# A change to a kernel

A Trainium2 kernel in Tile for eight cores. Each change is traced through the code before it is run; then its result is given, and at the end why.

## The inputs

From the reference program:

~~~python
kernel_name = 'mk_audio_tower_d1_tok_audfeat1024_r4_910d22'
~~~

The reference program's inputs, by name, type and shape, before any split over the cores:

~~~text
x: bfloat16 [32, 250, 256]
L0_tok_ln_gamma: bfloat16 [512]
L0_tok_ln_beta: bfloat16 [512]
L0_tok_W: bfloat16 [256, 512]
L0_tok_b: bfloat16 [256]
L0_attn_W_q: bfloat16 [256, 256]
L0_attn_W_k: bfloat16 [256, 256]
L0_attn_W_v: bfloat16 [256, 256]
L0_attn_b_q: bfloat16 [256]
L0_attn_b_k: bfloat16 [256]
L0_attn_b_v: bfloat16 [256]
L0_ffn_shared_up: bfloat16 [1024, 256]
L0_ffn_shared_gate: bfloat16 [1024, 256]
L0_ffn_shared_down: bfloat16 [256, 1024]
L0_ffn_routed_up: bfloat16 [7, 1024, 256]
L0_ffn_routed_gate: bfloat16 [7, 1024, 256]
L0_ffn_routed_down: bfloat16 [7, 256, 1024]
L0_ffn_router_w: bfloat16 [7, 256]
~~~

## The kernel

This version passes the check below.

~~~python
from concourse import bass, mybir
from concourse.dve_ops import TENSOR_TENSOR_REDUCE
from concourse.libnrt import PhysicalAddress, get_dma_mask_from_physical, logical_to_physical_core_id
from concourse.masks import make_identity
F32 = mybir.dt.float32
BF = mybir.dt.bfloat16
F16 = mybir.dt.float16
I32 = mybir.dt.int32
ACT = mybir.ActivationFunctionType
ALU = mybir.AluOpType
AX = mybir.AxisListType
CORES = ("core_a", "core_b", "hbm")
NB, T, D, FI, E, DFF = 4, 125, 256, 512, 7, 1024
TOK = NB * T
SL = 2 * TOK
GROUP = [list(range(8))]
GROUPS = [[7], [0, 1], [2, 3, 4], [5, 6]]
def input_shard_spec():
    return {
        "x": (CORES, None, None),
        "L0_ffn_shared_gate": (CORES, None),
        "L0_ffn_shared_up": (CORES, None),
        "L0_ffn_shared_down": (None, CORES),
        "L0_ffn_routed_gate": (None, CORES, None),
        "L0_ffn_routed_up": (None, CORES, None),
        "L0_ffn_routed_down": (None, None, CORES),
    }
def two(ap):
    return ap.rearrange("p (j t) -> p j t", j=2)
def kernel(tc, ins, outs):
    nc = tc.nc
    with (
        tc.sbuf_pool(name="const", bufs=1) as cp,
        tc.sbuf_pool(name="work", bufs=2) as wp,
        tc.psum_pool(name="psum", bufs=1) as pp,
    ):
        k = Kernel(tc, nc, ins, outs[0], cp, wp, pp)
        with tc.manual_schedule(engines={nc.tensor.engine, nc.scalar.engine, nc.vector.engine, nc.gpsimd.engine}):
            with tc.sbuf_pool(name="early", bufs=1) as ep:
                k.front(ep)
            with tc.sbuf_pool(name="late", bufs=1, reuse_waits="tile") as lp:
                k.ffn(lp)
class Kernel:
    def __init__(self, tc, nc, ins, out, cp, wp, pp):
        self.tc, self.nc, self.ins, self.out = tc, nc, ins, out
        self.cp, self.wp, self.pp = cp, wp, pp
    def bank(self, shape, dt, tag="g"):
        return self.pp.tile(shape, dt, name=tag, tag=tag, bufs=4 if tag == "g" else 2)
    def front(self, ep):
        nc, ins, cp, wp, tc = self.nc, self.ins, self.cp, self.wp, self.tc
        zero = ep.tile([128, 512], BF, name="zero")
        nc.vector.memset(zero[:], 0.0)
        xt = ep.tile([T, NB, FI], BF, name="xt")
        wtok = ep.tile([128, 2, FI], BF, name="wtok")
        xin = [ins["x"][b].rearrange("(t r) c -> t (r c)", r=2) for b in range(NB)]
        nc.scalar.preload_act_table_set("natural_log_exp_and_others")
        nc.scalar.dma_start(out=xt[:, 1, :], in_=xin[1])
        nc.scalar.dma_start(out=wtok[:], in_=ins["L0_tok_W"].rearrange("(k p) f -> p k f", p=128))
        for b in (0, 2, 3):
            nc.sync.dma_start(out=xt[:, b, :], in_=xin[b])
        gb = cp.tile([8, 128], BF, name="gb")
        rows = cp.tile([16, 128], BF, name="rows")
        nc.gpsimd.dma_start(out=gb[0:4, :], in_=ins["L0_tok_ln_gamma"].rearrange("(c p) -> c p", p=128))
        nc.gpsimd.dma_start(out=gb[4:8, :], in_=ins["L0_tok_ln_beta"].rearrange("(c p) -> c p", p=128))
        ident = self.ident = cp.tile([128, 128], BF, name="ident")
        make_identity(nc, ident[:])
        eps = cp.tile([128, 1], F32, name="eps")
        nc.gpsimd.memset(eps[:], 1e-5)
        ones = cp.tile([1, 128], BF, name="ones")
        nc.gpsimd.memset(ones[:], 1.0)
        btok = cp.tile([1, D], BF, name="btok")
        nc.gpsimd.dma_start(out=btok[:], in_=ins["L0_tok_b"].rearrange("(o d) -> o d", o=1))
        nc.gpsimd.dma_start(out=rows[0:2, :], in_=ins["L0_attn_b_q"].rearrange("(c p) -> c p", p=128))
        nc.gpsimd.dma_start(out=rows[2:16, :], in_=ins["L0_ffn_router_w"].rearrange("e (c p) -> (e c) p", p=128))
        bv = cp.tile([T, D], BF, name="bv")
        nc.gpsimd.dma_start(out=bv[:], in_=ins["L0_attn_b_v"].rearrange("(o d) -> o d", o=1).broadcast_to([T, D]))
        wq = ep.tile([128, 2, D], BF, name="wq")
        wk = ep.tile([128, 2, D], BF, name="wk")
        wv = ep.tile([128, 2, D], BF, name="wv")
        gn = ep.tile([128, 8, D], BF, name="gn")
        un = ep.tile([128, 8, D], BF, name="un")
        dn = ep.tile([128, 2, 8, 128], BF, name="dn")
        nc.sync.dma_start(out=gn[:, 7, :], in_=ins["L0_ffn_shared_gate"][:, :])
        nc.sync.dma_start(out=un[:, 7, :], in_=ins["L0_ffn_shared_up"][:, :])
        nc.sync.dma_start(out=dn[:, :, 7, :], in_=ins["L0_ffn_shared_down"].rearrange("(k p) f -> p k f", p=128))
        nc.sync.dma_start(out=wq[:], in_=ins["L0_attn_W_q"].rearrange("(k p) f -> p k f", p=128))
        nc.sync.dma_start(out=wk[:], in_=ins["L0_attn_W_k"].rearrange("(k p) f -> p k f", p=128))
        nc.sync.dma_start(out=wv[:], in_=ins["L0_attn_W_v"].rearrange("(k p) f -> p k f", p=128))
        for a, b in ((0, 2), (2, 7)):
            nc.sync.dma_start(out=gn[:, a:b, :], in_=ins["L0_ffn_routed_gate"][a:b].rearrange("e p h -> p e h"))
            nc.sync.dma_start(out=un[:, a:b, :], in_=ins["L0_ffn_routed_up"][a:b].rearrange("e p h -> p e h"))
            for k in range(2):
                nc.sync.dma_start(out=dn[:, k, a:b, :], in_=ins["L0_ffn_routed_down"][a:b, k * 128:(k + 1) * 128, :].rearrange("e p f -> p e f"))
        mine = self.mine = [ep.tile([128, len(g), 768], BF, name=f"mine{i}") for i, g in enumerate(GROUPS)]
        full = self.full = [cp.tile([128, 8, len(g), 768], BF, name=f"full{i}") for i, g in enumerate(GROUPS)]
        self.w = {e: full[i][:, :, j, :] for i, g in enumerate(GROUPS) for j, e in enumerate(g)}
        self.nw = 0
        def warm(n, tag=None):
            junk = self.bank([128, 512], F32) if tag else self.pp.tile([128, 512], F32, name="junk", tag=f"acc{self.nw % 2}")
            self.nw += not tag
            for _ in range(n):
                nc.tensor.matmul(junk[:], zero[:, 0:128], zero[:], start=True, stop=True)
        halves = []
        def wtrans(e, tag=None):
            i, j = next((i, g.index(e)) for i, g in enumerate(GROUPS) if e in g)
            if tag:
                p = self.bank([128, 768], BF, tag)
            else:
                p = self.pp.tile([128, 768], BF, name="wt", tag=f"acc{self.nw % 2}")
                self.nw += 1
            for k in range(2):
                nc.tensor.transpose(p[:, k * 128:(k + 1) * 128], gn[:, e, k * 128:(k + 1) * 128], ident[:])
            for k in range(2):
                nc.tensor.transpose(p[:, 256 + k * 128:256 + (k + 1) * 128], un[:, e, k * 128:(k + 1) * 128], ident[:])
            for k in range(2):
                nc.tensor.transpose(p[:, 512 + k * 128:512 + (k + 1) * 128], dn[:, k, e, :], ident[:])
            for h in range(2):
                halves.append(lambda copy, h=h: copy(mine[i][:, j, h * 384:(h + 1) * 384], p[:, h * 384:(h + 1) * 384]))
        def evac(n=1, copy=nc.scalar.copy):
            for _ in range(n):
                halves.pop(0)(copy)
        def stats(src, mv, j, name):
            st = wp.tile([T, 6], F32, name=name + "st")
            nc.vector.bn_stats(st[:], src)
            return lambda: nc.vector.bn_aggr(mv[:, j, :], st[:])
        def rsqrt(mv, name):
            n = mv.shape[1]
            r = wp.tile([T, n], F32, name=f"{name}rs{n}")
            nc.scalar.activation(r[:], mv[:, :, 1], ACT.Ln, bias=eps[0:T, :])
            nc.scalar.activation(r[:], r[:], ACT.Exp, scale=-0.5)
            return r
        def normalise(dst, src, mv, r, j):
            nc.vector.tensor_scalar(dst, src, mv[:, j, 0:1], r[:, j:j + 1], ALU.subtract, ALU.mult)
        h1 = self.h2 = cp.tile([T, NB, D], F32, name="h1")
        hnT = ep.tile([128, 2, TOK], BF, name="hnT")
        xn = [ep.tile([T, 2, FI], BF, name=f"xn{g}") for g in range(2)]
        hn = [x[:, :, 0:D] for x in xn]
        xnT = [ep.tile([128, 4, 2, T], BF, name=f"xnT{g}") for g in range(2)]
        mv1 = [wp.tile([T, 2, 2], F32, name=f"mv1{g}") for g in range(2)]
        mv2 = [wp.tile([T, 2, 2], F32, name=f"mv2{g}") for g in range(2)]
        mv3 = [wp.tile([T, 2, 2], F32, name=f"mv3{g}") for g in range(2)]
        wtT = ep.tile([128, 4, D], BF, name="wtT")
        wtg = ep.tile([128, 4, D], BF, name="wtg")
        colf = cp.tile([128, 4], F32, name="colf")
        colb = cp.tile([128, 4], BF, name="colb")
        brow = cp.tile([1, D], BF, name="brow")
        S = [slice(2 * g * T, (2 * g + 2) * T) for g in range(2)]
        B2 = [slice(2 * g, 2 * g + 2) for g in range(2)]
        def x_transpose(g, j):
            p = self.bank([128, 4, T + 1], BF)
            for c in range(4):
                nc.tensor.transpose(p[:, c, 0:T], xn[g][:, j, c * 128:(c + 1) * 128], ident[0:T, 0:T])
            return lambda: (nc.scalar.copy if j else nc.vector.tensor_copy)(xnT[g][:, :, j, :], p[:, :, 0:T])
        def project(g, j):
            q = self.bank([T, D], F32)
            for c in range(4):
                nc.tensor.matmul(q[:], xnT[g][:, c, j, :], wtg[:, c, :], start=(c == 0), stop=False)
            def finish():
                nc.tensor.matmul(q[:], ones[:, 0:T], brow[:], start=False, stop=True)
                nc.scalar.activation(h1[:, 2 * g + j, :], q[:], ACT.Relu)
            return finish
        def hn_transpose(g):
            p = self.bank([128, 2, 2, T + 1], BF)
            for c in range(2):
                for j in range(2):
                    nc.tensor.transpose(p[:, c, j, 0:T], hn[g][:, j, c * 128:(c + 1) * 128], ident[0:T, 0:T])
            nc.vector.tensor_copy(hnT[:, :, S[g]].rearrange("p c (j t) -> p c j t", j=2), p[:, :, :, 0:T])
        qT = ep.tile([128, 2, TOK], BF, name="qT")
        kT = ep.tile([128, 2, TOK], BF, name="kT")
        bqs = cp.tile([128, 2], BF, name="bqs")
        rwt = cp.tile([128, 14], BF, name="rwt")
        self.rw = rwt[:].rearrange("p (e c) -> p c e", c=2)
        vt = ep.tile([T, NB, D], BF, name="vt")
        pe = ep.tile([T, NB, T], BF, name="pe")
        peT = ep.tile([T, NB, T], BF, name="peT")
        nmax = cp.tile([T, NB], F32, name="nmax")
        rinv = cp.tile([T, NB], F32, name="rinv")
        onec = cp.tile([128, 1], BF, name="onec")
        nc.gpsimd.memset(onec[:], 1.0)
        hn3 = self.hn3 = cp.tile([T, NB, D], F16, name="hn3")
        hn3T = self.hn3T = cp.tile([128, 2, TOK], BF, name="hn3T")
        ident16 = self.ident16 = cp.tile([128, 128], F16, name="ident16")
        nc.gpsimd.tensor_copy(ident16[:], ident[:])
        def qk(g):
            pk = self.bank([128, 2, 2 * T], F32)
            pq = self.bank([128, 2, 2 * T], F32)
            for p, w in ((pk, wk), (pq, wq)):
                for m in range(2):
                    for k in range(2):
                        nc.tensor.matmul(p[:, m, :], w[:, k, m * 128:(m + 1) * 128], hnT[:, k, S[g]], start=(k == 0), stop=(k == 1))
            nc.scalar.copy(kT[:, :, S[g]], pk[:])
            if g:
                return lambda: nc.vector.tensor_scalar(qT[:, :, S[g]], pq[:], 0.0625, None, ALU.mult)
            return lambda: nc.scalar.activation(qT[:, :, S[g]], pq[:], ACT.Copy, scale=0.0625)
        def values(g):
            p = self.bank([T, 2, D], F32, "m")
            for j in range(2):
                b = 2 * g + j
                for k in range(2):
                    nc.tensor.matmul(p[:, j, :], hnT[:, k, b * T:(b + 1) * T], wv[:, k, :], start=(k == 0), stop=(k == 1))
            return lambda: nc.scalar.copy(vt[:, B2[g], :], p[:])
        def scores(g):
            sp = self.bank([T, 2, T], F32)
            for j in range(2):
                b = 2 * g + j
                kb = slice(b * T, (b + 1) * T)
                for k in range(2):
                    nc.tensor.matmul(sp[:, j, :], bqs[:, k:k + 1].broadcast_to([128, T]), kT[:, k, kb], start=(k == 0), stop=False)
                for k in range(2):
                    nc.tensor.matmul(sp[:, j, :], qT[:, k, kb], kT[:, k, kb], start=False, stop=(k == 1))
            return sp
        def rowmax(g, sp):
            nc.vector.tensor_reduce(nmax[:, B2[g]], sp[:], axis=AX.X, op=ALU.max, negate=True)
            for j in range(2):
                b = 2 * g + j
                nc.scalar.activation(pe[:, b, :], sp[:, j, :], ACT.Exp, bias=nmax[:, b:b + 1])
        def probs(g):
            p = self.bank([T, 2, T + 1], BF)
            for j in range(2):
                nc.tensor.transpose(p[:, j, 0:T], pe[:, 2 * g + j, :], ident[0:T, 0:T])
            nc.vector.tensor_copy(peT[:, B2[g], :], p[:, :, 0:T])
        def attend(g):
            z = self.bank([T, 2], F32, "m")
            p = self.bank([T, 2, D], F32)
            for j in range(2):
                nc.tensor.matmul(z[:, j:j + 1], peT[:, 2 * g + j, :], onec[0:T, :], start=True, stop=True)
            for j in range(2):
                b = 2 * g + j
                nc.tensor.matmul(p[:, j, :], peT[:, b, :], vt[:, b, :], start=True, stop=True)
            def add(j):
                b = 2 * g + j
                nc.vector.scalar_tensor_tensor(h1[:, b, :], p[:, j, :], rinv[:, b:b + 1], h1[:, b, :], ALU.mult, ALU.add)
            return lambda: nc.vector.reciprocal(rinv[:, B2[g]], z[:]), add
        def stats3(g):
            fs = [stats(h1[:, 2 * g + j, :], mv3[g], j, "c") for j in range(2)]
            for f in fs:
                f()
            return rsqrt(mv3[g], "c")
        def ln3(g, r):
            for j in range(2):
                b = 2 * g + j
                normalise(hn3[:, b, :], h1[:, b, :], mv3[g], r, j)
        def hn3_transpose(g):
            p = self.bank([128, 2, 2, T + 1], F16)
            for j in range(2):
                for c in range(2):
                    nc.tensor.transpose(p[:, c, j, 0:T], hn3[:, 2 * g + j, c * 128:(c + 1) * 128], ident16[0:T, 0:T])
            nc.vector.tensor_copy(hn3T[:, :, S[g]].rearrange("p c (j t) -> p c j t", j=2), p[:, :, :, 0:T])
        gather = tc.collective(replica_groups=GROUP, shared_outs=[f[:] for f in full], sems=len(GROUPS))
        cc = gather.__enter__()
        def send(i):
            cc.remote_dma_broadcast_einops(full[i][:], mine[i][:], remote_sem=cc.sems[i], repeat="R p e f -> S p R e f")
        warm(7)
        rp = self.bank([128, 8], BF, "m")
        nc.tensor.transpose(rp[:], gb[:], ident[0:8, 0:8])
        warm(1)
        def norm1(b, r):
            normalise(xn[b // 2][:, b % 2, :], xt[:, b, :], mv1[b // 2], r, b % 2)
        def stats1(b):
            return stats(xt[:, b, :], mv1[b // 2], b % 2, "a")
        def stats2(b):
            return stats(h1[:, b, :], mv2[b // 2], b % 2, "b")
        def scaled(c):
            nc.scalar.activation(wtg[:, c, :], pw[c // 2][:, c % 2, :], ACT.Copy, scale=colf[:, c:c + 1])
        a0 = stats1(0)
        a1 = stats1(1)
        a0()
        a1()
        r = rsqrt(mv1[0], "a")
        nc.vector.tensor_copy(colf[:], rp[:, 0:4])
        a0 = stats1(2)
        pw = []
        for h in range(2):
            p = self.pp.tile([128, 2, D], BF, name="pw", tag=f"acc{self.nw % 2}")
            self.nw += 1
            for c in range(2):
                for k in range(2):
                    nc.tensor.transpose(p[:, c, k * 128:(k + 1) * 128], wtok[:, k, (2 * h + c) * 128:(2 * h + c + 1) * 128], ident[:])
            pw.append(p)
        norm1(0, r)
        norm1(1, r)
        t0 = x_transpose(0, 0)
        t1 = x_transpose(0, 1)
        warm(3, "g")
        a1 = stats1(3)
        for c in range(4):
            scaled(c)
        t0()
        a0()
        a1()
        t1()
        r = rsqrt(mv1[1], "a")
        nc.vector.tensor_copy(colb[:], rp[:, 4:8])
        for h in range(2):
            nc.vector.tensor_copy(wtT[:, 2 * h:2 * h + 2, :], pw[h][:])
        q0 = project(0, 0)
        bp = self.bank([1, D], F32, "m")
        nc.tensor.matmul(bp[:], ones[:, 0:1], btok[:], start=True, stop=False)
        for c in range(4):
            nc.tensor.matmul(bp[:], colb[:, c:c + 1], wtT[:, c, :], start=False, stop=(c == 3))
        nc.scalar.copy(brow[:], bp[:])
        q1 = project(0, 1)
        norm1(2, r)
        norm1(3, r)
        t2 = x_transpose(1, 0)
        t2()
        q0()
        q1()
        t3 = x_transpose(1, 1)
        t3()
        a0 = stats2(0)
        a1 = stats2(1)
        a0()
        a1()
        r = rsqrt(mv2[0], "b")
        q2 = project(1, 0)
        q2()
        q3 = project(1, 1)
        q3()
        wtrans(7)
        warm(1, "g")
        a2 = stats2(2)
        for j in range(2):
            normalise(hn[0][:, j, :], h1[:, j, :], mv2[0], r, j)
        rp = self.bank([128, 16], BF, "m")
        nc.tensor.transpose(rp[:], rows[:], ident[0:16, 0:16])
        a3 = stats2(3)
        hn_transpose(0)
        evac(2)
        send(0)
        a2()
        a3()
        r = rsqrt(mv2[1], "b")
        for j in range(2):
            normalise(hn[1][:, j, :], h1[:, 2 + j, :], mv2[1], r, j)
        nc.vector.tensor_scalar(bqs[:], rp[:, 0:2], 0.0625, None, ALU.mult)
        q0 = qk(0)
        q0()
        hn_transpose(1)
        v0 = values(0)
        sp0 = scores(0)
        rowmax(0, sp0)
        nc.vector.tensor_copy(rwt[:], rp[:, 2:16])
        q1 = qk(1)
        q1()
        for b in range(NB):
            nc.gpsimd.tensor_add(h1[:, b, :], h1[:, b, :], bv[:])
        probs(0)
        v0()
        v1 = values(1)
        sp1 = scores(1)
        recip, add = attend(0)
        v1()
        rowmax(1, sp1)
        self.constants()
        recip()
        add(0)
        add(1)
        b0 = stats(h1[:, 0, :], mv3[0], 0, "c")
        wtrans(0)
        wtrans(1)
        evac(2)
        probs(1)
        b1 = stats(h1[:, 1, :], mv3[0], 1, "c")
        recip, add = attend(1)
        wtrans(2)
        evac(2)
        send(1)
        recip()
        add(0)
        add(1)
        wtrans(3)
        evac(1)
        b0()
        b1()
        r0 = rsqrt(mv3[0], "c")
        b2 = stats(h1[:, 2, :], mv3[1], 0, "c")
        b3 = stats(h1[:, 3, :], mv3[1], 1, "c")
        evac(1)
        wtrans(4)
        wtrans(5, "m")
        wtrans(6, "m")
        b2()
        b3()
        r1 = rsqrt(mv3[1], "c")
        nb = wp.tile([T, 2], F32, name="nb")
        nc.vector.scalar_tensor_tensor(nb[:], mv3[0][:, :, 0], -1.0, r0[:], ALU.mult, ALU.mult)
        for j in range(2):
            nc.scalar.activation(hn3[:, j, :], h1[:, j, :], ACT.Identity, scale=r0[:, j:j + 1], bias=nb[:, j:j + 1])
        for j in range(2):
            normalise(hn3[:, 2 + j, :], h1[:, 2 + j, :], mv3[1], r1, j)
        nc.scalar.preload_act_table_set("silu_and_others")
        hn3_transpose(0)
        hn3_transpose(1)
        evac(3, nc.vector.tensor_copy)
        self.router()
        evac(1)
        evac(4, nc.vector.tensor_copy)
        send(2)
        send(3)
        for i in range(len(GROUPS)):
            cc.wait_inc(cc.sems[i], 16, acquire=[full[i][:]])
        gather.__exit__(None, None, None)
    def router(self):
        nc, cp = self.nc, self.cp
        lp = self.bank([T, NB, E], F32)
        for b in range(NB):
            for k in range(2):
                nc.tensor.matmul(lp[:, b, :], self.hn3T[:, k, b * T:(b + 1) * T], self.rw[:, k, :], start=(k == 0), stop=(k == 1))
        iot = cp.tile([T, 2, NB, E], F32, name="iot")
        nc.gpsimd.iota(iot[:], pattern=[[0, 2], [0, NB], [1, E]], base=0, channel_multiplier=0, allow_small_or_imprecise_dtypes=True)
        lg = cp.tile([T, NB, 8], F32, name="lg")
        nc.gpsimd.memset(lg[:, :, E:], -3.0e38)
        nc.vector.tensor_copy(lg[:, :, 0:E], lp[:])
        mx = cp.tile([T, NB, 8], F32, name="mx")
        ix = cp.tile([T, NB, 8], mybir.dt.uint32, name="ix")
        for b in range(NB):
            nc.vector.max(mx[:, b, :], lg[:, b, :])
        for b in range(NB):
            nc.vector.max_index(ix[:, b, :], mx[:, b, :], lg[:, b, :])
        top = ix[:, :, 0:2].rearrange("p b i -> p i b").unsqueeze(3).broadcast_to([T, 2, NB, E])
        oh = self.oh = cp.tile([T, 2, NB, E], F32, name="oh")
        lt = cp.tile([T, 2, NB, E], F32, name="lt")
        mk = self.mk = cp.tile([T, NB, E], BF, name="mk")
        cm = self.cm = cp.tile([T, NB, E], BF, name="cm")
        nc.vector.tensor_tensor(oh[:], iot[:], top, ALU.is_equal)
        nc.vector.tensor_tensor(lt[:], iot[:], top, ALU.is_gt)
        nc.vector.tensor_tensor(mk[:], oh[:, 0], oh[:, 1], ALU.add)
        nc.vector.tensor_tensor(cm[:], lt[:, 0], lt[:, 1], ALU.add)
        ld = self.ld = cp.tile([T, NB, E], F32, name="ld")
        nc.vector.tensor_tensor(ld[:], lg[:, :, 0:E], mx[:, :, 0:1].broadcast_to([T, NB, E]), ALU.subtract)
        self.th = cp.tile([T, NB, E], F32, name="th")
    def slots_pe(self):
        nc = self.nc
        mk, cm = self.mk, self.cm
        sl = self.sl = self.bank([T, NB, E], F32, "m")
        nc.tensor.matmul(sl[:], self.upper[0:T, 0:T], mk[:], start=True, stop=False)
        for b in range(3):
            nc.tensor.matmul(sl[:, b + 1:, :], self.allone[0:T, 0:T], mk[:, b:b + 1, :].broadcast_to([T, 3 - b, E]), start=False, stop=False, skip_group_check=True)
        for b in range(NB):
            nc.tensor.matmul(sl[:], self.allone[0:T, 0:T], cm[:, b:b + 1, :].broadcast_to([T, NB, E]), start=False, stop=(b == 3))
        cn = self.cn = self.bank([T, 2, E], F32, "m")
        for i, src in enumerate((mk, cm)):
            for b in range(NB):
                nc.tensor.matmul(cn[:, i, :], self.allone[0:T, 0:T], src[:, b, :], start=(b == 0), stop=(b == 3))
    def constants(self):
        nc, cp = self.nc, self.cp
        allone = self.allone = cp.tile([128, 128], BF, name="allone")
        nc.gpsimd.memset(allone[:], 1.0)
        upper = self.upper = cp.tile([128, 128], BF, name="upper")
        nc.gpsimd.affine_select(upper[:], allone[:], pattern=[[1, 128]], compare_op=ALU.is_gt, fill=0.0, base=0, channel_multiplier=-1)
        slots16 = self.slots16 = cp.tile([T, SL], F16, name="slots16")
        nc.gpsimd.iota(slots16[:], pattern=[[1, SL]], base=0, channel_multiplier=0, allow_small_or_imprecise_dtypes=True)
        slotid = self.slotid = cp.tile([T, 8], F32, name="slotid")
        nc.gpsimd.iota(slotid[:], pattern=[[T, 8]], base=0, channel_multiplier=1, allow_small_or_imprecise_dtypes=True)
        xg = self.xg = cp.tile([128, 2, SL + TOK], BF, name="xg")
        nc.gpsimd.memset(xg[:, :, SL:], 0.0)
        yt = self.yt = [cp.tile([128, 2, TOK], BF, name=f"yt{i}") for i in range(2)]
        for t in yt:
            nc.gpsimd.memset(t[:], 0.0)
    def ffn(self, lp):
        tc, nc, cp, wp, pp = self.tc, self.nc, self.cp, self.wp, self.pp
        slots16, slotid, xg, yt = self.slots16, self.slotid, self.xg, self.yt
        acc = [pp.tile([T, 2, D], F32, name=f"acc{g}", tag=f"acc{g}") for g in range(2)]
        P = cp.tile([T, NB, SL], F16, name="P")
        s12 = cp.tile([T, 2, NB], F32, name="s12")
        cnt = cp.tile([1, 2, 8], I32, name="cnt")
        rng = cp.tile([T, 2, E], F32, name="rng")
        hbufs = [cp.tile([128, 8, TOK], BF, name="hs0"), lp.tile([128, 8, TOK], BF, name="hs1")]
        def slots_dve():
            nc.vector.memset(cnt[:], 1)
            tmp = cp.tile([T, 2, NB, E], F32, name="tmp")
            nc.vector.tensor_tensor(tmp[:], self.oh[:], self.sl[:].unsqueeze(1).broadcast_to([T, 2, NB, E]), ALU.mult)
            nc.vector.reduce_sum(s12[:], tmp[:], axis=AX.X)
            nc.vector.tensor_scalar(cnt[:, 0, 0:E], self.cn[0:1, 0, :], 1.0, None, ALU.max)
            nc.vector.tensor_copy(cnt[:, 1, 0:E], self.cn[0:1, 1, :])
            nc.vector.tensor_copy(rng[:, 0, :], self.cn[:, 1, :])
            nc.vector.tensor_tensor(rng[:, 1, :], self.cn[:, 0, :], rng[:, 0, :], ALU.add)
        pq = [wp.tile([T, TOK], F16, name=f"pq{i}", bufs=1) for i in range(2)]
        def build_p(h, b, eng=nc.vector, q=0):
            c = slice(h * TOK, (h + 1) * TOK)
            eng.tensor_scalar(pq[q][:], slots16[:, c], s12[:, 0, b:b + 1], None, ALU.is_equal)
            eng.tensor_scalar(P[:, b, c], slots16[:, c], s12[:, 1, b:b + 1], None, ALU.is_equal)
            eng.tensor_tensor(P[:, b, c], P[:, b, c], pq[q][:], ALU.add)
        def dispatch(h):
            for d in range(2):
                p = next_bank([128, TOK], F32) if h else self.bank([128, TOK], F32, "m")
                for b in range(NB):
                    nc.tensor.matmul(p[:], self.hn3[:, b, d * 128:(d + 1) * 128], P[:, b, h * TOK:(h + 1) * TOK], start=(b == 0), stop=(b == 3))
                (nc.vector.tensor_copy if h and d else nc.scalar.copy)(xg[:, d, h * TOK:(h + 1) * TOK], p[:])
        ring = []
        def next_bank(shape, dt):
            ring.append(0)
            i = (len(ring) + 1) % 6
            return self.bank(shape, dt) if len(ring) <= 10 or i < 4 or self.last else pp.tile(shape, dt, name="ga", tag=f"acc{i - 4}")
        self.last = False
        w = self.w[7]
        hs = hbufs[0]
        def sgate(r):
            g = self.bank([128, TOK], F32)
            u = self.bank([128, TOK], F32)
            for k in range(2):
                nc.tensor.matmul(g[:], w[:, r, k * 128:(k + 1) * 128], self.hn3T[:, k, :], start=(k == 0), stop=(k == 1))
            for k in range(2):
                nc.tensor.matmul(u[:], w[:, r, 256 + k * 128:256 + (k + 1) * 128], self.hn3T[:, k, :], start=(k == 0), stop=(k == 1))
            s = wp.tile([128, TOK], BF, name="s")
            v = wp.tile([128, TOK], BF, name="v")
            nc.scalar.activation(s[:], g[:], ACT.Silu)
            nc.scalar.copy(v[:], u[:])
            nc.vector.tensor_tensor(hs[:, r, :], s[:], v[:], ALU.mult)
        def sdown(r):
            for b in range(NB):
                nc.tensor.matmul(acc[b // 2][:, b % 2, :], hs[:, r, b * T:(b + 1) * T], w[:, r, 512:768],
                                 start=(r == 0 and b % 2 == 0), stop=(r == 7), skip_group_check=True)
        why = "counts and offsets of a 500-token top-2 dispatch, clamped to at least 1 when written"
        def load_regs(eng, row, lo, hi):
            return nc.values_load_multi_w_load_instructions(
                cnt[0:1, row, :], engines=[eng.engine], min_val=lo, max_val=hi, skip_runtime_bounds_check_because=why)[1]
        def widths(eng):
            ns = load_regs(eng, 0, 1, TOK)
            for i in range(0, 8, 4):
                eng.move_shape([eng.shape_register(e) for e in range(i, i + 4)], [[(1, ns[e]), (1, 1), (1, 1), (1, 1)] for e in range(i, i + 4)])
        xes, hss, ms = {}, {}, {}
        def fetch(e):
            xes[e] = wp.tile([128, 2, TOK], BF, name="xe")
            if e == 0:
                nc.vector.tensor_copy(xes[e][:], xg[:, :, 0:TOK])
            else:
                nc.gpsimd.tensor_copy(xes[e][:], xg[:, :, bass.ds(offp[e], TOK)])
        iw = cp.tile([T, 2, 2 * (T + E)], F16, name="iw")
        for q in range(2):
            for c in (0, T + 2 * E):
                nc.gpsimd.tensor_copy(iw[:, q, c:c + T], self.ident16[0:T, 0:T])
        W = iw[:, :, T:T + 2 * E].rearrange("t q (j e) -> t q j e", j=2)
        ws = cp.tile([T, 8], F32, name="ws")
        em = cp.tile([T, 8, E], F32, name="em")
        sw = cp.tile([T, 8, 2, E], F32, name="sw")
        def weight_ops():
            v = nc.vector
            ex = cp.tile([T, NB, E], F32, name="ex")
            den = cp.tile([T, NB, E], F32, name="den")
            zs = cp.tile([T, NB], F32, name="zs")
            ts = cp.tile([T, NB], F32, name="ts")
            em2 = cp.tile([T, 8, E], F32, name="em2")
            sid = slotid[:].unsqueeze(2).broadcast_to([T, 8, E])
            return [
                lambda: v.tensor_scalar(den[:], self.th[:], -1.0, 1.0, ALU.mult, ALU.add),
                lambda: v.reciprocal(den[:], den[:]),
                lambda: v.scalar_tensor_tensor(ex[:], self.th[:], 1.0, den[:], ALU.add, ALU.mult),
                lambda: v.reduce_sum(zs[:], ex[:], axis=AX.X),
                lambda: v.tensor_tensor(ex[:], ex[:], self.mk[:], ALU.mult),
                lambda: v.reduce_sum(ts[:], ex[:], axis=AX.X),
                lambda: v.scalar_tensor_tensor(ts[:], zs[:], 1e-9, ts[:], ALU.mult, ALU.add),
                lambda: v.reciprocal(ts[:], ts[:]),
                lambda: v.tensor_tensor(W, ex[:].rearrange("t (q j) e -> t q j e", j=2), ts[:].rearrange("t (q j) -> t q j", j=2).unsqueeze(3).broadcast_to([T, 2, 2, E]), ALU.mult),
                lambda: v.tensor_tensor(em[:], sid, rng[:, 0:1, :].broadcast_to([T, 8, E]), ALU.is_ge),
                lambda: v.tensor_tensor(em2[:], sid, rng[:, 1:2, :].broadcast_to([T, 8, E]), ALU.is_lt),
                lambda: v.tensor_tensor(em[:], em[:], em2[:], ALU.mult),
            ]
        later = []
        def then(n, op):
            later.append([n, op])
        def run_later():
            for x in [x for x in later if x[0] == 0]:
                x[1]()
            later[:] = [[n - 1, op] for n, op in later if n]
        def block(s):
            for q in range(2):
                p = self.bank([T, 2 * (T + E)], F32, "m") if s < EARLY else next_bank([T, 2 * (T + E)], F32)
                for j in range(2):
                    c = slice(j * T, j * T + T + E)
                    ci = slice(j * (T + E), (j + 1) * (T + E))
                    nc.tensor.matmul(p[:, c], P[:, 2 * q + j, s * T:(s + 1) * T], iw[:, q, ci], start=(j == 0), stop=(j == 1), skip_group_check=True)
                nc.vector.tensor_tensor(sw[:, s, q, :], p[:, T:T + E], em[:, s, :], ALU.mult)
                src = p[:].rearrange("t (j c) -> t j c", j=2)[:, :, 0:T]
                dst = cs[:, s, 2 * q * T:(2 * q + 2) * T].rearrange("t (j c) -> t j c", j=2)
                then(0, lambda copy=(nc.vector.tensor_copy if q else nc.scalar.copy), dst=dst, src=src: copy(dst, src))
            if s == 7:
                then(2, lambda: nc.vector.reduce_sum(ws[:], sw[:].rearrange("t s q e -> t s (q e)"), axis=AX.X))
        cs = lp.tile([T, 8, TOK], BF, name="cs")
        wops = weight_ops()
        EARLY = 3
        pieces = [(0, 0), (0, 1), (0, 2), (0, 3), (1, 0), (1, 1)]
        for r in range(8):
            if r == 7:
                fetch(0)
            sgate(r)
            if r == 0:
                nc.scalar.activation(self.th[:], self.ld[:], ACT.Tanh, scale=0.5)
            if r == 1:
                self.slots_pe()
                slots_dve()
                for b in (2, 3):
                    build_p(1, b, nc.gpsimd, 1)
            if 1 <= r < 7:
                build_p(*pieces.pop(0))
            if 2 <= r < 7:
                for _ in range(3 if r > 4 else 2):
                    wops.pop(0)()
            if r == 3:
                widths(nc.tensor)
            if r == 4:
                widths(nc.scalar)
            if r == 5:
                widths(nc.vector)
                offv = load_regs(nc.vector, 1, 0, SL)
                offp = load_regs(nc.gpsimd, 1, 0, SL)
            if r == 6:
                dispatch(0)
            if r >= 7:
                block(r - 7)
            if r >= 2:
                sdown(r - 2)
        def dyn(eng, e, ap):
            return ap.shape_from_register(eng.shape_register(e))
        ya = lp.tile([128, 2, SL + TOK], BF, name="ya")
        ys = lp.tile([T, 8, D], BF, name="ys")
        def rgate(e, r):
            pe = lambda ap: dyn(nc.tensor, e, ap)
            w, x = self.w[e], xes[e]
            if r == 0:
                hss[e] = hbufs[(e + 1) % 2]
            g = next_bank([128, TOK], F32)
            u = next_bank([128, TOK], F32)
            for k in range(2):
                nc.tensor.matmul(pe(g[:]), w[:, r, k * 128:(k + 1) * 128], pe(x[:, k, :]), start=(k == 0), stop=(k == 1))
            for k in range(2):
                nc.tensor.matmul(pe(u[:]), w[:, r, 256 + k * 128:256 + (k + 1) * 128], pe(x[:, k, :]), start=(k == 0), stop=(k == 1))
            s = wp.tile([128, TOK], BF, name="s")
            nc.scalar.activation(dyn(nc.scalar, e, s[:]), dyn(nc.scalar, e, g[:]), ACT.Silu)
            dv = lambda ap: dyn(nc.vector, e, ap)
            nc.vector.custom_op(TENSOR_TENSOR_REDUCE, out=dv(hss[e][:, r, :]), in0=dv(u[:]), in1=dv(s[:]), s0=0.0, s1=1.0)
        def rdown(e, r):
            pe = lambda ap: dyn(nc.tensor, e, ap)
            w = self.w[e]
            if r == 0:
                ms[e] = [self.bank([128, TOK], F32, "m") for c in range(2)]
            for c in range(2):
                nc.tensor.matmul(pe(ms[e][c][:]), w[:, r, 512 + c * 128:512 + (c + 1) * 128], pe(hss[e][:, r, :]), start=(r == 0), stop=(r == 7))
            if r == 7:
                y = yt[e % 2]
                for c in range(2):
                    if c and e == E - 1:
                        nc.vector.tensor_copy(dyn(nc.vector, e, y[:, c, :]), dyn(nc.vector, e, ms[e][c][:]))
                    else:
                        nc.scalar.activation(dyn(nc.scalar, e, y[:, c, :]), dyn(nc.scalar, e, ms[e][c][:]), ACT.Copy)
                if e >= E - 2:
                    then(0, lambda: nc.vector.tensor_copy(ya[:, :, bass.ds(offv[e], TOK)], y[:]))
                else:
                    nc.gpsimd.tensor_copy(ya[:, :, bass.ds(offp[e], TOK)], y[:])
        def slots_major(s):
            p = self.bank([T, D], BF)
            for c in range(2):
                nc.tensor.transpose(p[:, c * 128:(c + 1) * 128], ya[:, c, s * T:(s + 1) * T], self.ident[:])
            if s % 2:
                nc.vector.tensor_scalar(ys[:, s, :], p[:], ws[:, s:s + 1], None, ALU.mult)
            else:
                nc.scalar.activation(ys[:, s, :], p[:], ACT.Copy, scale=ws[:, s:s + 1])
        sums = []
        def add_block(b, s):
            if not sums:
                sums.extend(pp.tile([T, 2, D], F32, name=f"sum{g}", tag=f"acc{g}") for g in range(2))
            nc.tensor.matmul(sums[b // 2][:, b % 2, :], cs[:, s, b * T:(b + 1) * T], ys[:, s, :], start=(s == 0 and b % 2 == 0), stop=(s == 7), skip_group_check=True)
        def add_blocks(lo, hi):
            for s in range(lo, hi):
                for b in range(NB):
                    add_block(b, s)
        pending = []
        sh = lp.tile([T, NB, D], F32, name="sh")
        fin = [lp.tile([T, D], BF, name=f"fin{b}") for b in range(NB)]
        allf = [lp.tile([T, 7, D], BF, name=f"allf{b}") for b in range(NB)]
        when = [(0, 0), (0, 2), (1, 4), (2, 4), (3, 4), (4, 4), (5, 4)]
        sdown(6)
        for e in range(E):
            self.last = e == E - 1
            for r in range(8):
                rgate(e, r)
                run_later()
                if (e, r) == (0, 0):
                    sdown(7)
                if (e, r) == (0, 1):
                    dispatch(1)
                if e == 0 and 2 <= r < 4:
                    nc.scalar.copy(sh[:, 2 * r - 4:2 * r - 2, :], acc[r - 2][:])
                if (e, r) == (0, 5):
                    fetch(1)
                if r == 0 and 1 <= e < E - 1:
                    fetch(e + 1)
                if e == 1 and 2 <= r < 4:
                    g = slice(2 * r - 4, 2 * r - 2)
                    nc.gpsimd.tensor_tensor(self.h2[:, g, :], sh[:, g, :], self.h2[:, g, :], ALU.add)
                if (e, r) in when:
                    block(1 + when.index((e, r)))
                if e == 6 and r >= 5:
                    slots_major(r - 5)
                    if r == 7:
                        slots_major(3)
                pending.append((e, r))
                while len(pending) > (4 if pending[0][1] == 0 else 3):
                    rdown(*pending.pop(0))
        for x in pending:
            rdown(*x)
        run_later()
        add_blocks(0, 2)
        for s in range(4, 8):
            slots_major(s)
        for b in (0, 2):
            for s in (2, 3):
                add_block(b, s)
        for b in (0, 2, 1, 3):
            for s in range(2 if b % 2 else 4, 8):
                add_block(b, s)
            nc.vector.tensor_tensor(fin[b][:], sums[b // 2][:, b % 2, :], self.h2[:, b, :], ALU.add)
        self.deliver(fin, allf)
    def deliver(self, fin, allf):
        tc, nc = self.tc, self.nc
        o = self.out.rearrange("(r b) t d -> b t r d", b=NB)
        order = (0, 2, 1, 3)
        with tc.collective(replica_groups=GROUP, shared_outs=[a[:] for a in allf], sems=NB) as cc:
            for arm in tc.SwitchCoreId([nc.gpsimd.engine, nc.sync.engine], n=256):
                rank = arm.logical % 8
                chip = arm.logical - rank
                phys = [logical_to_physical_core_id(chip + r, arm.node_id_4, trn_type="TRN2") for r in range(8)]
                masks = [get_dma_mask_from_physical(p, phys[0]) for p in phys]
                assert phys[rank] == arm.pa.phys
                to = PhysicalAddress.from_phys(phys[0])
                if rank:
                    for b in order:
                        cc.remote_dma(allf[b][:, rank - 1, :], fin[b][:], remote_sem=cc.sems[b], pid=to.pnc, routing_id=to.rid, dma_engine_mask=masks[rank])
                else:
                    inc = sum(m.bit_count() for m in masks[1:])
                    cc.wait_entry_barrier(synchronizes=[a[:] for a in allf])
                    for b in order:
                        nc.sync.dma_start(out=o[b][:, 0], in_=fin[b][:])
                    for b in order:
                        cc.wait_inc(cc.sems[b], inc, acquire=[allf[b][:]])
                    for b in order:
                        nc.sync.dma_start(out=o[b][:, 1:], in_=allf[b][:])
~~~

## The check

Each version is built for the chip and then run in the instruction-level simulator with its race detector on. The run must end, and the outputs must be finite and agree with the reference within bounds. A version can fail by a data race, a semaphore race, a deadlock, NaN or inf, wrong values, a read of memory that it has not written, or a refusal by the build. The simulator fills memory that was never written with NaN and refuses most reads of bytes that still belong to an earlier tile. Tile gives a tile its slot at its first write; tiles of one tag take their slots in the order in which the code first writes them, while other ready work may be reordered; a deadlock over slots is found when the kernel is built.

## Change 1, to the kernel above

~~~diff
--- before.py
+++ after.py
@@ -356,11 +356,11 @@
         recip()
         add(0)
         add(1)
-        b0 = stats(h1[:, 0, :], mv3[0], 0, "c")
         wtrans(0)
         wtrans(1)
         evac(2)
         probs(1)
+        b0 = stats(h1[:, 0, :], mv3[0], 0, "c")
         b1 = stats(h1[:, 1, :], mv3[0], 1, "c")
         recip, add = attend(1)
         wtrans(2)
@@ -383,19 +383,18 @@
         b2()
         b3()
         r1 = rsqrt(mv3[1], "c")
-        nb = wp.tile([T, 2], F32, name="nb")
-        nc.vector.scalar_tensor_tensor(nb[:], mv3[0][:, :, 0], -1.0, r0[:], ALU.mult, ALU.mult)
-        for j in range(2):
-            nc.scalar.activation(hn3[:, j, :], h1[:, j, :], ACT.Identity, scale=r0[:, j:j + 1], bias=nb[:, j:j + 1])
+        nb = wp.tile([T, 1], F32, name="nb")
+        nc.vector.scalar_tensor_tensor(nb[:], mv3[0][:, 1, 0:1], -1.0, r0[:, 1:2], ALU.mult, ALU.mult)
+        nc.scalar.activation(hn3[:, 1, :], h1[:, 1, :], ACT.Identity, scale=r0[:, 1:2], bias=nb[:])
+        normalise(hn3[:, 0, :], h1[:, 0, :], mv3[0], r0, 0)
         for j in range(2):
             normalise(hn3[:, 2 + j, :], h1[:, 2 + j, :], mv3[1], r1, j)
         nc.scalar.preload_act_table_set("silu_and_others")
         hn3_transpose(0)
         hn3_transpose(1)
-        evac(3, nc.vector.tensor_copy)
+        evac(1)
         self.router()
-        evac(1)
-        evac(4, nc.vector.tensor_copy)
+        evac(5, nc.vector.tensor_copy)
         send(2)
         send(3)
         for i in range(len(GROUPS)):
~~~

### Trace

1. Hunks in order.
 - Hunk 1 moves `b0 = stats(h1[:, 0, :], mv3[0], 0, "c")` from before `wtrans(0)` to after `probs(1)`. It touches tag `cst` in `wp` (2 slots) and reads `h1[:, 0, :]`.
 - Hunk 2a shrinks `nb` to `[T, 1]`. Only batch 1 of `hn3` now goes through `ACT.Identity`; batch 0 goes through `normalise` on the vector engine.
 - Hunk 2b turns `evac(3, vector)` before the router into `evac(1)` on scalar, and `evac(1)` plus `evac(4, vector)` after it into `evac(5, vector)`. It touches the `halves` list, the PSUM tiles of tags acc0, acc1 and m, and `mine[2]` and `mine[3]`.

2. Hunk 1: does the later `bn_stats` read a changed `h1` or disturb the slots of `cst`? `add(0)` of `attend(0)` writes `h1[:, 0, :]` before both positions. The next `add` calls come from `attend(1)` and write batches 2 and 3. First writes of `cst` stay b0, b1, b2, b3, and `b0()` and `b1()` are issued ahead of the b2 statistics. Slots 0, 1, 0, 1 are therefore free in turn. The statistics are unchanged.

3. Hunk 2a, operands. `mv3[0][:, 1, 0:1]` is `[T, 1]`, `r0[:, 1:2]` is `[T, 1]`, and `nb` is `[T, 1]` F32 in SBUF. The result is -mean * r for batch 1, and `bias=nb[:]` is one value per partition, which ScalarE accepts. `normalise(hn3[:, 0, :], h1[:, 0, :], mv3[0], r0, 0)` computes (x - mean) * r with `mv[:, 0, 0:1]` and `r[:, 0:1]`, the same value as before. Both scalars are F32, so the shared-dtype rule for pointer scalars holds. `mv3[0]` was filled by `b0()` and `b1()`. All four batches of `hn3` have a writer before `hn3_transpose(0)` and `(1)`.

4. Hunk 2b, the list counted by hand. Each `wtrans` appends two closures, and `evac(n)` pops n from the front.
 - `wtrans(7)`: 2; `evac(2)`: 0; `send(0)` is complete.
 - `wtrans(0)`, `wtrans(1)`: 4; `evac(2)` pops expert 0, leaving 2.
 - `wtrans(2)`: 4; `evac(2)` pops expert 1, leaving 2; `send(1)` has experts 0 and 1.
 - `wtrans(3)`: 4; `evac(1)` and later `evac(1)` pop both halves of expert 2, leaving 2.
 - `wtrans(4)`, `wtrans(5, "m")`, `wtrans(6, "m")`: 8 entries, namely 3a 3b 4a 4b 5a 5b 6a 6b.
 The earlier version popped 3 + 1 + 4 = 8. The new one pops 1 + 5 = 6.

5. Which entries stay? `evac(1)` takes 3a; `evac(5, ...)` takes 3b, 4a, 4b, 5a, 5b. The closures 6a and 6b remain. Does anything pop them later? After `send(3)` come only the waits and `gather.__exit__`, and neither `ffn` nor `router` calls `evac`; `halves` is local to `front`. They are never executed.

6. What do they write? `GROUPS[3]` is `[5, 6]`, so expert 6 has i = 3, j = 1, and its closures fill `mine[3][:, 1, 0:384]` and `mine[3][:, 1, 384:768]`. The only writer of `mine[3]` is this closure form; there is no memset. `mine[3][:, 0, :]` is written by 5a and 5b, so the tile has its slot, but 768 columns on 128 partitions are unwritten.

7. Who reads them? `send(3)` passes `mine[i][:]` whole to `cc.remote_dma_broadcast_einops(full[i][:], mine[i][:], ...)`. Dependencies on 5a and 5b order that read, yet they supply nothing for j = 1. The source bytes hold the simulator's NaN fill. Further on, `self.w[6] = full[3][:, :, 1, :]` feeds `rgate(6, r)` and `rdown(6, r)`.

8. PSUM slots: can the leftover or the later pops block allocation? `wtrans(4)` reuses the acc slot of `wtrans(2)`, already popped. `hn3_transpose` and `lp` use tag g, which holds no `wtrans` tile. `sl` takes the m slot of expert 6, whose only accessors are the six transposes. `cn` takes expert 5's slot after 5a and 5b. Experts 3 and 4 are fully copied before `acc0` and `acc1` are written in `ffn`. No cycle forms.

9. Weighing: the statistics move and the split of the normalisation hold. The missing two pops are certain on every schedule and every core. The forecast is that `send(3)` will read expert 6's half of `mine[3]`, which nothing has written; NaN in those bytes might be how the fault is reported.

Verdict before the run: it reads memory that it has not written, or goes out of bounds (chance of passing: 2 in 100).

### Result

The version read memory that it had not written, or went out of bounds.

~~~text
concourse.bass_interp.WorkerFailure: Worker process crashed during simulation: 1 (exit code 1), 3 (exit code 1), 4 (exit code 1), 5 (exit code 1), 6 (exit code 1), 8 (exit code 1)
Worker 1 raised RuntimeError: Attempt to read data for sbuf tensor mine3_160 (id: 25) accessed memory that's partially uninitialized
(The other workers' errors are in this exception's `raised`, and on stderr.)
~~~

## Trying a fix

Steps 4 to 7 found this fault: worker 1's partially uninitialized `mine3_160` (id 25) is `mine[3]`, whose expert 6 half lacks its two copies when `send(3)` reads it. Two more pops are due before that send; extending the vector group after the router keeps the change's single scalar copy before it.

~~~diff
--- before.py
+++ after.py
@@ -395,5 +395,5 @@
         evac(1)
         self.router()
-        evac(5, nc.vector.tensor_copy)
+        evac(7, nc.vector.tensor_copy)
         send(2)
         send(3)
~~~

With 1 + 7 pops the eight entries 3a to 6b are all copied before `send(2)` and `send(3)`, so both sources are whole. The router and `hn3_transpose` draw only on tag g, so they need no slot held by the experts' transposes; `sl`, `cn` and `acc` are written later. No buffer is added. A fault hidden behind the early read remains possible, but the moved statistics and the split normalisation keep their operands. Chance of passing: 95 in 100.

The patched version passed the check.

The run confirms that draining all eight entries before the sends ends the refused read, and that the 1 + 7 split builds without a deadlock over slots; the patched version was not run on a chip. The patch cures the fault and keeps all of the change except its count of vector copies after the router. Turning the `evac(1)` before `self.router()` into `evac(3)` is another place to mend; that was not run. The moved `b0` and the split normalisation were not tested alone.

## Why change 1 failed

The rule that never-written bytes may as a rule not be read comes from the check; the missing writes come from the code. A whole-tile send is ordered behind the writes that the code issues ahead of it, and no wait can stand in for one that is never issued. Before the change, the `evac` counts ahead of the sends emptied the list, so every half of `mine[3]` had its copy.

A chip would be harmed (not run): every core would broadcast whatever those bytes held, and expert 6 would compute with them in place of its weights, which were loaded and transposed but never copied into `mine[3]`.

The trace in hindsight. The forecast was right. Step 4 decided it by counting, step 5 named the closures left, and step 6 placed them in `mine[3]`. Recounting also upholds step 8: `wtrans(2)` and `wtrans(4)` both take acc1, and `sl` and `cn` take the m slots of experts 5 and 6. The result settles the doubt left in step 9 over how the fault would be reported: the partly written source itself was refused. It also bears out step 8, since a deadlock over slots is found when the kernel is built, and this version reached the simulator. The patched version passed with both the moved `b0` and the split normalisation, which agrees with steps 2 and 3.

To carry over. When a change redistributes calls that drain a deferred list, such as `evac(n)` on `halves`, total the appended and removed entries up to the last call, then check that each read, such as the whole-tile `send` of `mine[3]`, comes after the closures that write the bytes it reads.
